# A change to a kernel

A Trainium2 kernel in raw Bass. Each change is traced through the code before it is run; then its result is given, and at the end why.

## The inputs

From the reference program:

~~~python
kernel_name = 'mk_cond_seq_d4_seqx_r8_38a781'
~~~

The reference program's inputs, by name, type and shape:

~~~text
x: float32 [32, 128, 144]
cond_1152: float32 [32, 144]
L0_cond_w_adaln: float32 [144, 864]
L0_cond_b_adaln: float32 [864]
L0_cond_w_qkv: float32 [144, 432]
L0_cond_b_qkv: float32 [432]
L0_cond_w_proj: float32 [144, 144]
L0_cond_b_proj: float32 [144]
L0_cond_w_gate: float32 [144, 4]
L0_cond_w1: float32 [4, 144, 576]
L0_cond_b1: float32 [4, 576]
L0_cond_w2: float32 [4, 576, 144]
L0_cond_b2: float32 [4, 144]
L1_cond_W_qkv: float32 [144, 432]
L1_cond_b_qkv: float32 [432]
L1_cond_W_proj: float32 [144, 144]
L1_cond_b_proj: float32 [144]
L1_cond_W_fc1: float32 [144, 576]
L1_cond_b_fc1: float32 [576]
L1_cond_W_fc2: float32 [576, 144]
L1_cond_b_fc2: float32 [144]
L1_cond_W_ada: float32 [144, 864]
L1_cond_b_ada: float32 [864]
L2_cond_g1: float32 [1]
L2_cond_g2: float32 [1]
L2_cond_qkv_w: float32 [432, 144]
L2_cond_qkv_b: float32 [432]
L2_cond_qg: float32 [1]
L2_cond_kg: float32 [1]
L2_cond_proj_w: float32 [144, 144]
L2_cond_proj_b: float32 [144]
L2_cond_fc1_w: float32 [576, 144]
L2_cond_fc1_b: float32 [576]
L2_cond_fc2_w: float32 [144, 576]
L2_cond_fc2_b: float32 [144]
L2_cond_ada_w: float32 [864, 144]
L2_cond_ada_b: float32 [864]
L3_cond_qkv_w: float32 [144, 432]
L3_cond_qkv_b: float32 [432]
L3_cond_proj_w: float32 [144, 144]
L3_cond_proj_b: float32 [144]
L3_cond_fc1_w: float32 [144, 576]
L3_cond_fc1_b: float32 [576]
L3_cond_fc2_w: float32 [576, 144]
L3_cond_fc2_b: float32 [144]
L3_cond_ada_w: float32 [144, 864]
L3_cond_ada_b: float32 [864]
~~~

## The kernel

This version passes the check below. Parts that the changes do not touch are left out, as marked.

~~~python
import math
from contextlib import ExitStack
from functools import partial
import concourse.bass as bass
from concourse import mybir
F32 = mybir.dt.float32
F32R = mybir.dt.float32r
BF16 = mybir.dt.bfloat16
I32 = mybir.dt.int32
ALU = mybir.AluOpType
ACT = mybir.ActivationFunctionType
AX = mybir.AxisListType
B, T, C = 32, 128, 144
H, D = 16, 9
HID = 576
E = 4
L = 4
G = 4
NG = B // G
TG = G * T
CM = 128
CR_CH = C - CM
REM = 4 * CR_CH + 2
# ... lines 24 to 26 left out
TB = T // H
# ... lines 28 to 31 left out
PAD = 128 - TAIL
VS = D + 1
VW = H * VS + 32
CR = 64
# ... lines 36 to 40 left out
UNITS = 8
AHEAD = 5
# ... lines 43 to 56 left out
def turned_at(l, g):
    return 16 * l + 3 + g if g < 7 else None
# ... lines 59 to 63 left out
def prepared_mlp(l, g):
    m, nxt = 16 * l + 8, 16 * l + 16
# ... lines 66 to 74 stand in the diff
    l, which, g = k // 16, k % 16 // 8, k % 8
# ... lines 76 to 78 left out
def build(nc, io):
    ctx = ExitStack()
    with ctx:
        def sb(name, shape, dt=F32):
            return ctx.enter_context(nc.sbuf_tensor(name, shape, dt))
        def sem(name):
            return ctx.enter_context(nc.semaphore(name))
        X = sb("X", [T, B, C])
        ident = sb("ident", [128, 128])
        maskb = sb("maskb", [TB, 2, T], BF16)
        identb = sb("identb", [128, 128], BF16)
        masks = sb("masks", [128, 2])
        gains = sb("gains", [128, 4])
        g12 = sb("g12", [128, 2])
        mhalf = sb("mhalf", [128, G])
        si = sb("si", [128, B])
        sir = sb("sir", [CR_CH + 1, B])
        wqkv = sb("wqkv", [CM, L, 3 * C])
        wproj = sb("wproj", [CM, L, C])
        wfc1_t = sb("wfc1", [CM, E * HID + PAD])
        wfc1 = wfc1_t[:, 0:E * HID].rearrange("p (e n) -> p e n", e=E)
        wfc2 = sb("wfc2", [128, E, KT, C])
        wgate = sb("wgate", [CM, E])
        rqkv = sb("rqkv", [REM, L, 3 * C], F32R)
        rproj = sb("rproj", [REM, L, C], F32R)
        rfc1_t = sb("rfc1", [REM, E * HID + PAD], F32R)
        rfc1 = rfc1_t[:, 0:E * HID].rearrange("p (e n) -> p e n", e=E)
        rgate = sb("rgate", [REM - 2, E], F32R)
        modm = sb("modm", [CM, L, 4, B])
        modr = sb("modr", [REM - 2, L, 4, B])
# ... lines 109 to 117 left out
        hr = sb("hr", [REM, 3, TG], F32R)
        parts = sb("parts", [QK_ROWS, 3, 3, TG], BF16)
# ... lines 120 to 122 left out
        negm = sb("negm", [T, G, 2, 64], BF16)
        mT = sb("mT", [128, G, T], BF16)
        pick = sb("pick", [128, 8, T], BF16)
        prob = sb("prob", [T, 4, 512])
        V = sb("V", [T, 3, G, VW])
        OT = sb("OT", [128, 2, 4, T])
# ... lines 129 to 133 left out
        onr = sb("onr", [REM, TG], F32R)
# ... lines 135 to 146 left out
        prob_f = prob[:].rearrange("p a n -> p (a n)")
        hid_f = hid[:].rearrange("p k t -> p (k t)")
        def by_token(n):
# ... lines 150 to 167 stand in the diff
        bank = [ctx.enter_context(nc.psum_tensor(f"bank{i}", [128, 512], F32)) for i in range(8)]
        qk_scr = nc.dram_tensor("qk_scr", [2, 2, 3, D, H, TG], BF16, kind="Internal").ap()
# ... lines 170 to 181 stand in the diff
        q_g = [sem("q_g0"), sem("q_g1")]
        s_ada, s_ht, s_hr, s_qk, s_qt = sem("s_ada"), sem("s_ht"), sem("s_hr"), sem("s_qk"), sem("s_qt")
        s_v, s_sm, s_mt, s_st, s_pv = sem("s_v"), sem("s_sm"), sem("s_mt"), sem("s_st"), sem("s_pv")
        s_otok, s_ont, s_onr, s_pj = sem("s_otok"), sem("s_ont"), sem("s_onr"), sem("s_pj")
        s_fc1, s_y, s_lg, s_vt = sem("s_fc1"), sem("s_y"), sem("s_lg"), sem("s_vt")
        a_si, a_gt, a_ht, a_p1, a_qt = sem("a_si"), sem("a_gt"), sem("a_ht"), sem("a_p1"), sem("a_qt")
        a_sq, a_exp, a_v, a_ot, a_ont = sem("a_sq"), sem("a_exp"), sem("a_v"), sem("a_ot"), sem("a_ont")
        a_gelu, a_ha, a_oa, a_vt = sem("a_gelu"), sem("a_ha"), sem("a_oa"), sem("a_vt")
        d_set, d_wa, d_ws, d_mod, d_stat = sem("d_set"), sem("d_wa"), sem("d_ws"), sem("d_mod"), sem("d_stat")
        d_mv, d_hm, d_hr, d_rep = sem("d_mv"), sem("d_hm"), sem("d_hr"), sem("d_rep")
        d_r1, d_sm, d_mt, d_rec = sem("d_r1"), sem("d_sm"), sem("d_mt"), sem("d_rec")
        d_on, d_onr, d_gate, d_ss = sem("d_on"), sem("d_onr"), sem("d_gate"), sem("d_ss")
        d_nw, d_qn, d_top, d_cw, d_y = sem("d_nw"), sem("d_qn"), sem("d_top"), sem("d_cw"), sem("d_y")
# ... lines 195 to 200 stand in the diff
            chunks += [("qkv", l), ("proj", l)]
        NEAR = 2
        EARLY = len(chunks)
# ... lines 204 to 208 left out
        def staged(i):
            return i % NST if i < EARLY else i - EARLY
# ... lines 211 to 219 left out
        y_base = [8 * sum(Y_OF[:l]) for l in range(L + 1)]
        def operand(l, side, n, U, s, i):
# ... lines 222 to 226 left out
            at = (G * c + b) * TG
# ... lines 228 to 273 stand in the diff
                sp.dma_start(wfc1[:, at, :], w1[0:CM, :]).then_inc(done, 16)
                sp.dma_start(wfc2[:, at, 0:KT - 1, :], w2[0:128 * (KT - 1), :].rearrange("(k p) c -> p k c", p=128)) \
# ... lines 276 to 294 stand in the diff
                sp.dma_start(gbuf[:, i1 % 2, :, :].rearrange("t b c -> t (b c)"),
                             gate_scr[l, w, G * g:G * g + G, :].rearrange("b c -> (b c)").unsqueeze(0)
                             .to_broadcast([T, G * C])).then_inc(q_g[i1 % 2], 16)
            def write_parts(l, n):
# ... lines 299 to 302 left out
                for m in range(3):
# ... lines 304 to 306 left out
                    for side in range(2):
# ... lines 308 to 316 left out
                        for part in range(3):
                            sp.dma_start(tok_scr[p, side, :, :, part, a:b].rearrange("c b d h w -> (d h) (c b) w"),
# ... lines 319 to 328 stand in the diff
                    sp.wait_ge(s_v, CR + 2 * 26)
# ... lines 330 to 352 left out
            def masks_in():
                sp.wait_ge(s_st, CR + 16 * 24)
                sp.wait_ge(s_sm, CR + 16 * 24)
                for r in range(3):
                    for s in range(2):
                        for side in range(2):
                            row = 64 * s + KS
                            sp.dma_start(qk[row:row + TB, side, r].rearrange("r h t -> r (h t)")
                                         .rearrange("r (x t) -> r x t", t=T),
                                         maskb[:, side, :].unsqueeze(1).to_broadcast([TB, 8 * G, T])) \
                                .then_inc(q_mask, 16)
# ... lines 364 to 374 stand in the diff
                for g in range(8):
                    if g < 6:
                        write_parts(l, n0 + g + 2)
                        read_parts(l, n0 + g + 2)
# ... lines 379 to 389 stand in the diff
                    masks_in()
                for g in range(8):
# ... lines 392 to 401 left out
                    if l == 3:
# ... lines 403 to 409 stand in the diff
            sp.wait_ge(q_out, 16 * NG)
# ... lines 411 to 437 stand in the diff
                for b in range(G):
                    mm = pe.transpose(bank[o][:, T * b:T * b + T], xn[:, i % 2, b, 0:CM], ident[:])
                mm.then_inc(s_ht, 1)
# ... lines 441 to 450 left out
            def q_and_k(l, n, m, o):
                out = bank[o][0:QK_ROWS, :]
                if l == 2:
                    pe.wait_ge(d_qn, CR + 8 * (n - 16) + (8 if m else 4))
                    qs, _ = by_token(n)
                    for b in range(G):
                        mm = pe.transpose(out[:, T * b:T * b + T], qs[:, b, QK_ROWS * m:QK_ROWS * m + QK_ROWS], ident[:])
                    mm.then_inc(s_qk, 1)
                    return
                k = 16 * l + n % 8
                cols = slice(QK_ROWS * m, QK_ROWS * m + QK_ROWS)
                wait_normed(k)
                h, r = hT[:, slot_of(k), :], hr[:, slot_of(k), :]
                if l == 3:
                    h, r = (x.rearrange("c (b i y z) -> c y b i z", b=G, i=TB, y=4) for x in (h, r))
                pe.matmul(out, wqkv[:, l, cols], h, start=True, stop=False)
                pe.matmul(out, rqkv[:, l, cols], r, start=False, stop=True).then_inc(s_qk, 1)
# ... lines 468 to 497 left out
            def scores_for_max(l, U):
                n = U // UNITS
                pe.wait_ge(d_sm, CR + 2 * U)
                if U % UNITS == 0:
                    for s in range(2):
                        pe.wait_ge(q_r[n % 3][s], fetched(n))
                for i in range(4):
                    for s in range(2):
                        mm = pe.matmul(bank[s][:, T * i:T * i + T], operand(l, 0, n, U, s, i),
                                       operand(l, 1, n, U, s, i), start=True, stop=True)
                        if i == 3:
                            mm.then_inc(s_sm, 1)
# ... lines 510 to 550 left out
            def on_rem(n, o):
                pe.wait_ge(g_ox, CR + n + 1)
                for b in range(G):
# ... lines 554 to 559 stand in the diff
                    out, at = bank[o][:, C * (b % 2):C * (b % 2) + C], slice(T * b, T * b + T)
                    pe.matmul(out, OnT[:, at], wproj[:, l, :], start=True, stop=False)
                    mm = pe.matmul(out, onr[:, at], rproj[:, l, :], start=False, stop=True)
# ... lines 563 to 605 stand in the diff
                    pe.wait_ge(d_hm, CR + 4 * (NTH[m0 + 2] + 1))
                start_layer(l)
                for g in range(8):
                    n, m = n0 + g, m0 + g
                    new = turned_at(l, g)
                    for u in range(UNITS):
                        U = UNITS * n + u
# ... lines 613 to 728 left out
            def mlp(l):
# ... lines 730 to 832 left out
                def after_seq(g, b):
# ... lines 834 to 837 left out
                    if l == 1 and g in (4, 6):
                        n = N + (g - 4) // 2
                        o = 7 - b % 2
                        if b == 0:
                            pe.wait_ge(d_hm, CR + 4 * (NTH[first_of] + 1))
                        elif b == 1:
                            pe.wait_ge(a_ht, CR + 4 * (NTH[first_of] + 1))
# ... lines 845 to 850 stand in the diff
# ... lines 851 to 859 left out
                for g in range(8):
# ... lines 861 to 864 left out
                    for e in range(E if l == 0 else 1):
                        f0 = fc1_base[l] + FC1_OF[l] * g + KT * e
                        for t in range(KT):
                            first(e, f0, h, (t,))
                            if e == 0:
# ... lines 870 to 876 stand in the diff
                            project(l, N - 1, 1, 7)
                if l == 1:
                    pe.wait_ge(d_hm, CR + 4 * (NTH[M + 2] + 1))
# ... lines 880 to 882 left out
                    for b in range(G):
                        if b < 2:
                            pe.wait_ge(d_r1, CR + 3 * (N + 1) + 2 + b)
# ... lines 886 to 895 stand in the diff
        @block.scalar
        def _(act):
            for x in (a_si, a_gt, a_ht, a_p1, a_qt, a_sq, a_exp, a_v, a_ot, a_ont, a_gelu, a_ha, a_oa,
                      a_vt):
                act.sem_inc(x, CR)
# ... lines 901 to 906 stand in the diff
                                   scale=modm[:, l, 2 * w + 1, at:at + 1], bias=modm[:, l, 2 * w, at:at + 1]) \
                        .then_inc(a_ht, 1)
# ... lines 909 to 962 left out
            def out_rem(n, o):
                act.wait_ge(s_onr, CR + n + 1)
                act.wait_ge(d_onr, CR + n)
                act.activation(ohi[:], bank[o][0:REM - 2, :], ACT.Copy).then_inc(a_oa, 1)
# ... lines 967 to 986 stand in the diff
                    n, m = n0 + g, m0 + g
                    new = turned_at(l, g)
                    q0 = 2 if l == 2 else 0
                    for u in range(UNITS):
                        U = UNITS * n + u
# ... lines 992 to 1018 left out
            def mlp(l):
# ... lines 1020 to 1068 left out
                if l == 1:
                    part1(N + 1, 1, 7)
                    part1(N + 1, 2, 6)
# ... lines 1072 to 1093 stand in the diff
                n = WIDTH[what]
                rows = REM - 2 if what == "gate" else REM
                if i < EARLY:
                    dve.wait_ge(q_st[i % NST],
                                sum((16 if chunks[x][0] == "gate" else 32) for x in range(i % NST, i + 1, NST)))
                else:
                    dve.wait_ge(q_late[i - EARLY], 32)
                st = stage[0:rows, staged(i), 0:n]
                out = rgate[:] if what == "gate" else SPLIT[what][:, slot(what, k), :]
                dve.wait_ge(d_ws, CR + (i if i < EARLY else i + 1))
                dve.tensor_copy(wtmp[0:rows, 0:n], st).then_inc(d_wa, 1)
                dve.wait_ge(d_wa, CR + i + 1)
                dve.scalar_tensor_tensor(out, wtmp[0:rows, 0:n].bitcast(F32), masks[0:rows, 1:2], st,
                                         ALU.mult, ALU.add).then_inc(d_ws, 1)
# ... lines 1108 to 1110 left out
            def stats(k, seqs=range(G)):
                i, g = NTH[k], k % 8
                if k >= 8:
                    dve.wait_ge(g_x, CR + 2 * (k - 7))
                dve.wait_ge(d_mv, CR + 4 * i)
                for b in seqs:
                    dve.bn_stats(stat[:, b, :], X[:, G * g + b, :]).then_inc(d_stat, 1)
                if i >= 2:
                    dve.wait_ge(*normal(ORDER[i - 2]))
                for b in seqs:
                    dve.wait_ge(d_stat, CR + 4 * i + b + 1)
                    dve.bn_aggr(mv[:, i % 2, b, :], stat[:, b, :]).then_inc(d_mv, 1)
            def normalise(k):
                i, l, g = NTH[k], k // 16, k % 8
                p = i % 2
                dve.wait_ge(g_rs, CR + i + 1)
                dve.wait_ge(d_mv, CR + 4 * (i + 1))
                dve.wait_ge(s_hr, CR + i - 1)
                dve.wait_ge(s_ht, CR + i - 1)
                for b in range(G):
                    x = X[:, G * g + b, :]
                    if l == 2:
                        dve.tensor_scalar(xn[:, p, b, :], x, rstd[:, p, b:b + 1], None, ALU.mult).then_inc(d_xn, 1)
                    else:
                        dve.tensor_scalar(xn[:, p, b, :], x, mv[:, p, b, 0:1], rstd[:, p, b:b + 1],
                                          ALU.subtract, ALU.mult).then_inc(d_xn, 1)
# ... lines 1137 to 1193 left out
            def head_max(l, U, s):
                n, u = U // UNITS, U % UNITS
                b = u // 2
                dve.wait_ge(s_sm, CR + 2 * U + s + 1)
                if u % 2 == 0 and s == 0:
                    dve.wait_ge(s_mt, CR + U // 2 - 3)
                dve.tensor_reduce(negm[:, b, s, 4 * (u % 2):4 * (u % 2) + 4],
                                  bank[s][:].rearrange("q (h k) -> q h k", k=T),
                                  AX.X, ALU.max, negate=True).then_inc(d_sm, 1)
# ... lines 1203 to 1228 left out
                return bank[o][:, 0:2 * C].rearrange("t (b c) -> t b c", b=2)
# ... lines 1230 to 1255 stand in the diff
                    n, m = n0 + g, m0 + g
                    new = turned_at(l, g)
                    nxt = turned_at(l, g + 1) if g < 6 else 16 * l + 8 + g - 4
                    q0 = 2 if l == 2 else 0
                    for u in range(UNITS):
                        U = UNITS * n + u
# ... lines 1262 to 1324 left out
            def mlp(l):
                m0, N = 16 * l + 8, 8 * l + 8
                def experts(g, e, q):
# ... lines 1328 to 1331 left out
                    for b in (2 * q, 2 * q + 1):
                        y = bank[4 + q][:, C * (b % 2):C * (b % 2) + C]
                        w = cw[:, b, e:e + 1]
                        if e == 0:
                            ins = dve.tensor_scalar(acc[:, b, :], y, w, None, ALU.mult)
# ... lines 1337 to 1342 stand in the diff
                        normed(4 * N - 1)
# ... lines 1344 to 1370 left out
                    if g == 0:
                        for q in range(2):
                            dve.wait_ge(s_pj, CR + 2 * N - 1 + q)
# ... lines 1374 to 1382 stand in the diff
                        gated(i1, q, acc[:, 2 * q:2 * q + 2, :] if l == 0 else pair_of(4 + q))
                if l == 1:
                    rest1(N + 1, 1, 7)
# ... lines 1386 to 1432 stand in the diff
            for l in range(1, L):
# ... lines 1434 to 1436 left out
        def _(pool):
            for x in (g_zero, g_set, g_ra, g_rb, g_rc, g_rd, g_rs, g_xn, g_xr, g_p2, g_p3, g_x, g_ew, g_ox):
                pool.sem_inc(x, CR)
            def prepare(k):
                factor(k)
                rows(k)
                copies(k)
# ... lines 1444 to 1479 left out
            def copies(k):
                i = NTH[k]
                p = i % 2
                pool.wait_ge(*normal(k))
                pool.wait_ge(s_hr, CR + i - 1)
                pool.tensor_copy(xr[:, p], xn[:, p, :, CM:C].unsqueeze(2).to_broadcast([T, G, 4, CR_CH])).then_inc(g_xr, 1)
# ... lines 1486 to 1496 left out
            def add_to_x(i1):
                g = i1 % 8
                for q in range(2):
                    pool.wait_ge(d_gate, CR + 2 * i1 + q + 1)
                    x = X[:, G * g + 2 * q:G * g + 2 * q + 2, :]
                    pool.tensor_tensor(x, x, gx[:, q, :, :], ALU.add).then_inc(g_x, 1)
# ... lines 1503 to 1514 stand in the diff
                    prepare(3)
# ... lines 1516 to 1562 left out
# ... lines 1563 to 1569 stand in the diff
class Inputs:
    pass
def kernel(**inputs):
# ... lines 1573 to 1577 left out
    def put(name, a):
        a = np.ascontiguousarray(a)
        arrays["in_" + name] = a
        return nc.dram_tensor("in_" + name, list(a.shape), F32, kind="ExternalInput").ap()
# ... lines 1582 to 1584 left out
    io = Inputs()
    io.x = given("x")
    io.cT = given("cond_1152", turned=True)
    io.ident = put("ident", np.eye(128, dtype=np.float32))
    masks = np.zeros((128, 2), np.float32)
    masks[CR_CH:2 * CR_CH, 0] = masks[3 * CR_CH:4 * CR_CH, 0] = -1.0
    masks[2 * CR_CH:4 * CR_CH, 1] = masks[REM - 1, 1] = -1.0
    io.masks = put("masks", masks)
    own = np.arange(T)[None, :] // 4 % TB == np.arange(TB)[:, None]
    io.block_mask = put("block_mask", np.stack([np.where(own, 0.0, MASK), own], axis=1).astype(np.float32))
    io.gains = [given("L2_cond_" + x) for x in ("g1", "g2", "qg", "kg")]
    ada = [("L0_cond_w_adaln", "L0_cond_b_adaln"), ("L1_cond_W_ada", "L1_cond_b_ada"),
           ("L2_cond_ada_w", "L2_cond_ada_b"), ("L3_cond_ada_w", "L3_cond_ada_b")]
# ... lines 1598 to 1616 left out
    ada, qkv, proj = pairs(ada, 2), qkv_pairs(qkv), pairs(proj, 2)
# ... lines 1618 to 1622 left out
    io.ada_w, io.ada_b = [w for w, _ in ada], [b for _, b in ada]
    io.qkv_w, io.proj_w = [w for w, _ in qkv], [w for w, _ in proj]
    io.gate_w = given("L0_cond_w_gate")
    def rest(what, k):
        if what == "gate":
            return io.gate_w[CM:C, :], None
        w, b = {"qkv": qkv, "proj": proj, "fc1": fc1}[what][k]
        return w[CM:C, :], b
    io.rest = rest
    io.mlp = lambda k: (fc1[k][0], fc2[k][0], fc2[k][1])
    io.out = nc.dram_tensor("out", [B, T, C], F32, kind="ExternalOutput").ap()
# ... lines 1634 to 1636 left out
~~~

## The check

Each version is built for the chip and then run in the instruction-level simulator with its race detector on. The run must end, and the outputs must be finite and agree with the reference within bounds. A version can fail by a data race, a semaphore race, a deadlock, NaN or inf, wrong values, a read of memory that it has not written, or a refusal by the build. The simulator fills memory that was never written with NaN and refuses most reads of bytes that still belong to an earlier tile.

## Change 1, to the kernel above

~~~diff
--- before.py
+++ after.py
@@ -66,9 +66,9 @@
     if l == L - 1:
         return {1: [m + 4], 2: [m + 5], 3: [m + 6], 4: [m + 7]}.get(g, [])
     return {0: [], 1: [m + 4], 2: [nxt], 3: [m + 5], 4: [m + 6, nxt + 1], 5: [m + 7], 6: [nxt + 2], 7: [nxt + 3]}[g]
-BY_POOL = [k for l in range(L) for k in ([0, 1, 2, 3] if l == 0 else []) + [turned_at(l, g) for g in range(1, 7)]
+BY_POOL = [k for l in range(L) for k in ([3] if l == 0 else []) + [turned_at(l, g) for g in range(1, 7)]
            + [16 * l + 10, 16 * l + 11]]
-BY_DVE = [k for l in range(L) for g in range(8) for k in prepared_mlp(l, g)]
+BY_DVE = [0, 1, 2] + [k for l in range(L) for g in range(8) for k in prepared_mlp(l, g)]
 NTH_POOL = {k: i for i, k in enumerate(BY_POOL)}
 NTH_DVE = {k: i for i, k in enumerate(BY_DVE)}
 def slot_of(k):
@@ -150,18 +150,21 @@
             room = prob_f if n < 18 else hid_f
             return (room[:, 0:G * 2 * C].rearrange("t (b n) -> t b n", b=G),
                     room[:, G * 2 * C:(G + 2) * 2 * C].rearrange("t (b n) -> t b n", b=2))
-        maskf = prob_f[0:TB, 0:2 * T].rearrange("p (a t) -> p a t", a=2)
+        wfc2_f = wfc2[:].rearrange("p e k c -> p (e k c)")
+        maskf = wfc2_f[0:TB, L * C:L * C + 2 * T].rearrange("p (a t) -> p a t", a=2)
+        gsb = wfc2_f[0:2 * B, 0:L * C].rearrange("b (l n) -> b l n", l=L)
         vt = [wfc1[0:TOK_V[0], E - 1, 0:TG], wfc2[0:TOK_V[1], E - 1].rearrange("p k c -> p (k c)")[:, 0:TG]]
         rt = wfc2[:, E - 1].rearrange("p k c -> p (k c)")[:, TG:TG + G * 2 * H].rearrange("t (b h) -> t b h", b=G)
         def turned_v(n):
             room = qk[0:G * D, n - 24, 2].rearrange("p h t -> p (h t)").bitcast(F32) if n < 26 else hid_f[0:G * D]
             return room[:, 0:H * T]
-        gsb = parts[0:B].rearrange("p m a t -> p (m a t)").bitcast(F32)[:, 0:L * 2 * C].rearrange("b (l n) -> b l n", l=L)
         qk_f = qk[:].rearrange("p a r h t -> p (a r h t)").bitcast(F32)
-        ada = qk_f[:, 0:L * 6 * C].rearrange("p (l n) -> p l n", l=L)
-        adar = qk_f[0:CR_CH + 1, L * 6 * C:2 * L * 6 * C].rearrange("p (l n) -> p l n", l=L)
-        ada4 = qk_f[:, 2 * L * 6 * C:2 * L * 6 * C + 2 * 2 * 4 * 4 * CR_CH] \
-            .rearrange("p (a k n) -> p a k n", a=4, k=4)
+        at1, at2 = 4 * TG, 16 * TG
+        ada = qk_f[:, at1:at1 + L * 6 * C].rearrange("p (l n) -> p l n", l=L)
+        adar = qk_f[0:CR_CH + 1, at2:at2 + L * 6 * C].rearrange("p (l n) -> p l n", l=L)
+        mods_m = qk_f[0:2 * B, at1 + L * 6 * C:at1 + L * 6 * C + 2 * CM].rearrange("b (s c) -> b s c", s=2)
+        mods_r = qk_f[0:2 * B, at2 + L * 6 * C:at2 + L * 6 * C + 2 * (REM - 2)] \
+            .rearrange("b (s k c) -> b s k c", s=2, c=CR_CH)
         NST = 3
         wtmp = hid_f[0:REM, NST * HID:NST * HID + HID].bitcast(F32R)
         stage = hid_f[0:REM, 0:NST * HID].rearrange("p (s n) -> p s n", s=NST)
@@ -170,12 +173,14 @@
         tok_scr = nc.dram_tensor("tok_scr", [2, 2, 4, G, 3, D, H, 32], BF16, kind="Internal").ap()
         v_scr = nc.dram_tensor("v_scr", [2, 4, G, D, H, 32], F32, kind="Internal").ap()
         gate_scr = nc.dram_tensor("gate_scr", [L, 2, B, C], F32, kind="Internal").ap()
-        q_c, q_x0, q_x1, q_w0 = sem("q_c"), sem("q_x0"), sem("q_x1"), sem("q_w0")
+        q_si, q_id, q_c, q_w0 = sem("q_si"), sem("q_id"), sem("q_c"), sem("q_w0")
+        q_wp = sem("q_wp")
+        q_x, q_x3 = [sem(f"q_x{i}") for i in range(3)], sem("q_x3")
         q_ada = [sem(f"q_ada{l}") for l in range(L)]
         q_w1 = sem("q_w1")
         q_st = [sem(f"q_st{i}") for i in range(NST)]
         q_late, q_w2 = [sem(f"q_late{i}") for i in range(L - 1)], sem("q_w2")
-        q_gs, q_out = sem("q_gs"), sem("q_out")
+        q_gs, q_out = [sem(f"q_gs{l}") for l in range(L)], sem("q_out")
         q_w = sem("q_w")
         q_r = [[sem(f"q_r{r}{s}") for s in range(2)] for r in range(3)]
         q_vw, q_vr, q_mask = sem("q_vw"), sem("q_vr"), sem("q_mask")
@@ -195,6 +200,7 @@
         g_zero, g_set, g_ra, g_rb, g_rc = sem("g_zero"), sem("g_set"), sem("g_ra"), sem("g_rb"), sem("g_rc")
         g_rd, g_rs, g_xn, g_xr, g_p2, g_p3 = sem("g_rd"), sem("g_rs"), sem("g_xn"), sem("g_xr"), sem("g_p2"), sem("g_p3")
         g_x, g_ew, g_ox, d_xn = sem("g_x"), sem("g_ew"), sem("g_ox"), sem("d_xn")
+        s_mod, d_ms = sem("s_mod"), sem("d_ms")
         block = ctx.enter_context(nc.Block())
         chunks = [("qkv", 0), ("proj", 0), ("gate", 0)] + [("fc1", L - 1 + e) for e in range(E)]
         for l in range(1, L):
@@ -228,46 +234,35 @@
             return tile.rearrange("r h t -> r (h t)")[:, at + i:at + TG:4]
         @block.sync
         def _(sp):
-            def load_chunk(i):
+            def load_chunk(i, q=sp):
                 what, k = chunks[i]
                 n = WIDTH[what]
                 done = q_st[i % NST] if i < EARLY else q_late[i - EARLY]
                 if NST <= i < EARLY:
                     sp.wait_ge(d_ws, CR + i - NST + 1)
                 src, bias = io.rest(what, k)
-                sp.dma_start(stage[0:4 * CR_CH, staged(i), 0:n], src.unsqueeze(0).to_broadcast([4, CR_CH, n])) \
+                q.dma_start(stage[0:4 * CR_CH, staged(i), 0:n], src.unsqueeze(0).to_broadcast([4, CR_CH, n])) \
                     .then_inc(done, 16)
                 if bias is not None:
-                    sp.dma_start(stage[4 * CR_CH:REM, staged(i), 0:n], bias.unsqueeze(0).to_broadcast([2, n])) \
+                    q.dma_start(stage[4 * CR_CH:REM, staged(i), 0:n], bias.unsqueeze(0).to_broadcast([2, n])) \
                         .then_inc(done, 16)
-            sp.dma_start(si[:], io.cT[0:CM]).then_inc(q_c, 16)
-            sp.wait_ge(d_set, CR + 1)
-            sp.dma_start(sir[0:CR_CH], io.cT[CM:C]).then_inc(q_c, 16)
-            sp.dma_start(ident[:], io.ident).then_inc(q_c, 16)
-            sp.dma_start(masks[:], io.masks).then_inc(q_c, 16)
-            sp.dma_start(maskf, io.block_mask).then_inc(q_c, 16)
-            for i, a in enumerate(io.gains):
-                sp.dma_start(gains[:, i:i + 1], a.unsqueeze(0).to_broadcast([128, 1])).then_inc(q_c, 16)
-            sp.dma_start(ada[:, 0, :], io.ada_w[0][0:CM, :]).then_inc(q_ada[0], 16)
-            sp.dma_start(adar[0:CR_CH, 0, :], io.ada_w[0][CM:C, :]).then_inc(q_ada[0], 16)
-            sp.dma_start(adar[CR_CH:CR_CH + 1, 0, :], io.ada_b[0].unsqueeze(0)).then_inc(q_ada[0], 16)
-            xv = io.x.rearrange("b t c -> t b c")
-            sp.dma_start(X[:, 0:2 * G, :], xv[:, 0:2 * G, :]).then_inc(q_x0, 16)
-            sp.dma_start(wqkv[:, 0, :], io.qkv_w[0][0:CM, :]).then_inc(q_w0, 16)
-            sp.dma_start(wproj[:, 0, :], io.proj_w[0][0:CM, :]).then_inc(q_w0, 16)
-            for i in range(NEAR):
-                load_chunk(i)
-            for l in range(1, L):
+            def load_ada(l):
                 sp.dma_start(ada[:, l, :], io.ada_w[l][0:CM, :]).then_inc(q_ada[l], 16)
                 sp.dma_start(adar[0:CR_CH, l, :], io.ada_w[l][CM:C, :]).then_inc(q_ada[l], 16)
                 sp.dma_start(adar[CR_CH:CR_CH + 1, l, :], io.ada_b[l].unsqueeze(0)).then_inc(q_ada[l], 16)
-            sp.dma_start(X[:, 2 * G:B, :], xv[:, 2 * G:B, :]).then_inc(q_x1, 16)
-            for l in range(L):
+            def save_gates(l):
                 sp.wait_ge(a_gt, CR + l + 1)
-                sp.dma_start(gate_scr[l].rearrange("w b c -> b w c"), gsb[:, l, :].rearrange("b (w c) -> b w c", w=2)) \
-                    .then_inc(q_gs, 16)
-            for i in range(NEAR, NST + NEAR):
-                load_chunk(i)
+                sp.dma_start(gate_scr[l].rearrange("w b c -> (w b) c"), gsb[:, l, :]).then_inc(q_gs[l], 16)
+            xv = io.x.rearrange("b t c -> t b c")
+            load_ada(0)
+            sp.dma_start(X[:, 0:G, :], xv[:, 0:G, :]).then_inc(q_x[0], 16)
+            load_chunk(0)
+            sp.dma_start(wqkv[:, 0, :], io.qkv_w[0][0:CM, :]).then_inc(q_w0, 16)
+            sp.dma_start(X[:, G:2 * G, :], xv[:, G:2 * G, :]).then_inc(q_x[1], 16)
+            load_ada(1)
+            sp.dma_start(X[:, 2 * G:3 * G, :], xv[:, 2 * G:3 * G, :]).then_inc(q_x[2], 16)
+            load_ada(2)
+            load_ada(3)
             def load_mlp(k, done):
                 w1, w2, b2 = io.mlp(k)
                 at = slot("fc1", k)
@@ -276,19 +271,21 @@
                     .then_inc(done, 16)
                 sp.dma_start(wfc2[0:TAIL, at, KT - 1, :], w2[128 * (KT - 1):HID, :]).then_inc(done, 16)
                 sp.dma_start(wfc2[TAIL:TAIL + 1, at, KT - 1, :], b2.unsqueeze(0)).then_inc(done, 16)
-            def far_weights():
-                for l in range(1, L):
-                    sp.dma_start(wqkv[:, l, :], io.qkv_w[l][0:CM, :]).then_inc(q_w1, 16)
-                    sp.dma_start(wproj[:, l, :], io.proj_w[l][0:CM, :]).then_inc(q_w1, 16)
-                sp.dma_start(wgate[:], io.gate_w[0:CM, :]).then_inc(q_w1, 16)
-                for e in range(E):
-                    load_mlp(L - 1 + e, q_w1)
-            def late_weights():
-                sp.wait_ge(s_y, CR + y_base[1])
-                for i in range(EARLY, len(chunks)):
-                    load_chunk(i)
-                for l in range(1, L):
-                    load_mlp(l - 1, q_w2)
+            def far_weights(g):
+                if g < E:
+                    load_mlp(L - 1 + g, q_w1)
+                if 0 < g < L:
+                    sp.dma_start(wqkv[:, g, :], io.qkv_w[g][0:CM, :]).then_inc(q_w1, 16)
+                    sp.dma_start(wproj[:, g, :], io.proj_w[g][0:CM, :]).then_inc(q_w1, 16)
+                if g == 0:
+                    sp.dma_start(wgate[:], io.gate_w[0:CM, :]).then_inc(q_w1, 16)
+            def late_weights(g):
+                if g == 0:
+                    sp.wait_ge(s_y, CR + y_base[1])
+                    for i in range(EARLY, len(chunks)):
+                        load_chunk(i)
+                if g % 2 and g // 2 < L - 1:
+                    load_mlp(g // 2, q_w2)
             def load_gates(i1):
                 l, w, g = i1 // 16, i1 % 16 // 8, i1 % 8
                 sp.wait_ge(d_gate, CR + 2 * i1 - 2)
@@ -319,10 +316,10 @@
                                          src[:, part].rearrange("r (a w) -> r a w", w=32)).then_inc(q_w, 16)
             def read_parts(l, n):
                 p, r = n % 2, n % 3
-                if n < 3:
+                if 1 <= n < 3:
                     sp.wait_ge(d_mod, CR + L)
-                    sp.wait_ge(s_ada, CR + L)
-                else:
+                    sp.wait_ge(s_mod, CR + L)
+                if n >= 3:
                     sp.wait_ge(s_st, CR + 16 * (n - 2))
                     sp.wait_ge(s_sm, CR + 16 * (n - 2))
                 if n == 26:
@@ -364,11 +361,19 @@
             def attention(l):
                 n0, m0 = 8 * l, 16 * l
                 if l == 0:
-                    sp.wait_ge(q_gs, 16 * L)
+                    write_parts(0, 0)
+                    read_parts(0, 0)
+                    for i in range(L):
+                        save_gates(i)
+                    write_parts(0, 1)
+                    read_parts(0, 1)
+                    sp.wait_ge(q_gs[0], 16)
                     load_gates(0)
-                    for n in range(2):
-                        write_parts(0, n)
-                        read_parts(0, n)
+                    sp.dma_start(X[:, 3 * G:B, :], xv[:, 3 * G:B, :]).then_inc(q_x3, 16)
+                    for i in range(NEAR, NST + NEAR):
+                        load_chunk(i)
+                    for i in range(1, L):
+                        sp.wait_ge(q_gs[i], 16)
                 if l == 2:
                     write_parts(l, n0 + 1)
                     read_parts(l, n0 + 1)
@@ -379,11 +384,13 @@
                         if l == 3:
                             turn_values(n0 + g + 2)
                     load_gates(m0 + g + 1)
+                    if l == 0 and g < 5:
+                        far_weights(g)
                     if l == 0 and 1 <= g <= 4:
                         for i in range(3 + 2 * g, 5 + 2 * g):
                             load_chunk(i)
-                    if l == 1 and g == 0:
-                        late_weights()
+                    if l == 1:
+                        late_weights(g)
             def mlp(l):
                 m0, n = 16 * l + 8, 8 * l + 8
                 if l == 2:
@@ -403,7 +410,6 @@
                         sp.wait_ge(g_x, CR + 2 * (m0 + g + 1))
                         sp.dma_start(io.out.rearrange("b t c -> t b c")[:, G * g:G * g + G, :], X[:, G * g:G * g + G, :]) \
                             .then_inc(q_out, 16)
-            far_weights()
             for l in range(L):
                 attention(l)
                 mlp(l)
@@ -411,27 +417,28 @@
         @block.tensor
         def _(pe):
             for x in (s_ada, s_ht, s_hr, s_qk, s_qt, s_v, s_sm, s_mt, s_st, s_pv, s_otok, s_ont, s_onr, s_pj, s_fc1,
-                      s_y, s_lg, s_vt):
+                      s_y, s_lg, s_vt, s_mod):
                 pe.sem_inc(x, CR)
             def layer_mods(l):
                 pe.wait_ge(q_ada[l], 48)
-                pe.wait_ge(d_rep, CR + l + 1)
-                if l >= 2:
-                    pe.wait_ge(d_mod, CR + l - 1)
-                    pe.wait_ge(a_gt, CR + l - 1)
-                o = 3 * (l % 2)
-                for k, col in enumerate((0, C, 3 * C, 4 * C)):
-                    pe.matmul(bank[o][:, B * k:B * k + B], ada[:, l, col:col + CM], si[:], start=True, stop=False)
-                    pe.matmul(bank[o][:, B * k:B * k + B], adar[:, l, col:col + CM], sir[:], start=False, stop=True)
-                for k in range(4):
-                    out = bank[o + 1][0:REM - 2, B * k:B * k + B]
-                    pe.matmul(out, ada4[:, 2 * (l % 2), k, :], si[:], start=True, stop=False)
-                    pe.matmul(out, ada4[0:CR_CH + 1, 2 * (l % 2) + 1, k, :], sir[:], start=False, stop=True)
-                for k, col in enumerate((2 * C, 5 * C)):
-                    pe.matmul(bank[o + 2][0:B, C * k:C * k + C], si[:], ada[:, l, col:col + C], start=True, stop=False)
-                    mm = pe.matmul(bank[o + 2][0:B, C * k:C * k + C], sir[:], adar[:, l, col:col + C],
-                                   start=False, stop=True)
+                if l:
+                    pe.wait_ge(d_ms, CR + l)
+                    pe.wait_ge(a_gt, CR + l)
+                for w in range(2):
+                    out, cols = bank[7][B * w:B * w + B, 0:3 * C], slice(3 * C * w, 3 * C * w + 3 * C)
+                    pe.matmul(out, si[:], ada[:, l, cols], start=True, stop=False)
+                    mm = pe.matmul(out, sir[:], adar[:, l, cols], start=False, stop=True)
                 mm.then_inc(s_ada, 1)
+            def turn_mods(l):
+                pe.wait_ge(d_ms, CR + l + 1)
+                if l:
+                    pe.wait_ge(d_mod, CR + l)
+                for s in range(2):
+                    pe.transpose(bank[4][:, 2 * B * s:2 * B * s + 2 * B], mods_m[:, s, :], ident[0:2 * B, 0:2 * B])
+                for s in range(2):
+                    mm = pe.transpose(bank[4][0:REM - 2, 2 * B * (s + 2):2 * B * (s + 3)],
+                                      mods_r[:, s].rearrange("b k c -> b (k c)"), ident[0:2 * B, 0:2 * B])
+                mm.then_inc(s_mod, 1)
             def t_main(k, o):
                 i = NTH[k]
                 pe.wait_ge(*normal(k))
@@ -554,6 +561,9 @@
                     mm = pe.transpose(bank[o][0:REM - 2, T * b:T * b + T], Onr[:, b].rearrange("t r c -> t (r c)"), ident[:])
                 mm.then_inc(s_onr, 1)
             def project(l, n, q, o):
+                if n == 0:
+                    pe.wait_ge(q_wp, 16)
+                    pe.wait_ge(d_ws, CR + NEAR)
                 pe.wait_ge(a_ont, CR + n + 1)
                 pe.wait_ge(d_onr, CR + n + 1)
                 for b in (2 * q, 2 * q + 1):
@@ -563,43 +573,50 @@
                 mm.then_inc(s_pj, 1)
             def start_layer(l):
                 U0 = 64 * l
-                if l == 1:
-                    pe.wait_ge(d_top, CR + 2 * 8)
-                if l == 3:
-                    pe.wait_ge(q_mask, 16 * 12)
                 for i in range(AHEAD):
-                    scores_for_max(l, U0 + i)
+                    if l in (0, 2):
+                        scores_for_max(l, U0 + i)
                     if i in (2, 4):
                         turn_max((U0 + i) // 2 - 1)
                 scores(l, U0)
             def attention(l):
                 n0, m0, last = 8 * l, 16 * l, 64 * l + 64
                 if l == 0:
-                    pe.wait_ge(q_w0, 32)
-                    pe.wait_ge(d_ws, CR + NEAR)
-                    pe.wait_ge(d_mod, CR + L)
-                    pe.wait_ge(a_gt, CR + L)
+                    layer_mods(0)
+                    turn_mods(0)
                     t_rem(0, 5)
                     t_main(0, 6)
-                    q_and_k(l, 0, 0, 0)
-                    q_and_k(l, 0, 1, 1)
-                    q_and_k(l, 0, 2, 2)
-                    pe.wait_ge(d_hm, CR + 4)
+                    pe.wait_ge(q_w0, 16)
+                    pe.wait_ge(d_ws, CR + 1)
+                    pe.wait_ge(d_set, CR + 2)
+                    for m in range(3):
+                        q_and_k(l, 0, m, m)
+                    layer_mods(1)
                     t_rem(1, 5)
                     t_main(1, 6)
+                    pe.wait_ge(d_mod, CR + 1)
                     values(l, 0, 0, 3)
                     values(l, 0, 1, 4)
-                    pe.wait_ge(d_r1, CR + 3)
                     for m in range(3):
+                        pe.wait_ge(d_r1, CR + m + 1)
                         q_and_k(l, 1, m, m)
+                    pe.wait_ge(a_v, CR + 2)
+                    turn_mods(1)
+                    layer_mods(2)
                     pe.wait_ge(d_hm, CR + 8)
                     t_rem(2, 5)
+                    pe.wait_ge(a_ht, CR + 8)
                     t_main(2, 6)
-                    pe.wait_ge(a_v, CR + 2)
+                    turn_mods(2)
+                    layer_mods(3)
+                    turn_mods(3)
+                    pe.wait_ge(d_mod, CR + 4)
                     values(l, 1, 0, 3)
                     values(l, 1, 1, 4)
                     pe.wait_ge(d_r1, CR + 6)
                     pe.wait_ge(a_v, CR + 4)
+                    pe.wait_ge(a_gt, CR + L)
+                    pe.wait_ge(d_set, CR + 3)
                 elif l == 2:
                     pe.wait_ge(a_qt, CR + 4 * 3)
                 else:
@@ -845,6 +862,14 @@
                         else:
                             pe.wait_ge(a_qt, CR + 4 * (n - 16) + b - 1)
                         q_and_k_by_token(n, b, o)
+                    if l in (0, 2) and g == 7:
+                        if b == 0 and l == 0:
+                            pe.wait_ge(d_top, CR + 2 * 8)
+                        if b == 0 and l == 2:
+                            pe.wait_ge(q_mask, 16 * 12)
+                        scores_for_max(l + 1, UNITS * N + b)
+                        if b == 3:
+                            scores_for_max(l + 1, UNITS * N + 4)
                     if l == 1 and g in (5, 7) and b == 3:
                         pe.wait_ge(a_ht, CR + 4 * (NTH[M + (g - 3) // 2] + 1))
                         q_and_k(2, N + (g - 5) // 2, 0, 6)
@@ -870,7 +895,7 @@
                                 after_tile(g, t)
                         for b in range(G):
                             second(e, g, f0, b)
-                            if e == 0:
+                            if e == (E - 1 if l == 0 and g == 7 else 0):
                                 after_seq(g, b)
                         if g == 0 and e == 0:
                             project(l, N - 1, 0, 6)
@@ -886,10 +911,8 @@
                         else:
                             pe.wait_ge(a_qt, CR + 4 * (N + 2 - 16) + b - 1)
                         q_and_k_by_token(N + 2, b, 7 - b % 2)
-            pe.wait_ge(q_c, 16 * 9)
             pe.wait_ge(a_si, CR + 2)
-            for l in range(L):
-                layer_mods(l)
+            pe.wait_ge(q_id, 16 * 2)
             for l in range(L):
                 attention(l)
                 mlp(l)
@@ -901,6 +924,8 @@
             def mod_main(k, o, seqs=range(G)):
                 l, w, g = k // 16, k % 16 // 8, k % 8
                 act.wait_ge(s_ht, CR + NTH[k] + 1)
+                if k == 0:
+                    act.wait_ge(d_mod, CR + 1)
                 for b in seqs:
                     at = G * g + b
                     act.activation(hT[:, slot_of(k), T * b:T * b + T], bank[o][:, T * b:T * b + T], ACT.Identity,
@@ -967,20 +992,25 @@
             def attention(l):
                 n0, m0, last = 8 * l, 16 * l, 64 * l + 64
                 if l == 0:
+                    gates(0)
                     mod_main(0, 6)
                     round_rem(0)
                     for m in range(3):
                         part1(0, m, m)
+                    gates(1)
                     mod_main(1, 6)
                     round_rem(1)
                     values_out(0, 0, 0, 3)
                     values_out(0, 0, 1, 4)
                     for m in range(3):
                         part1(1, m, m)
+                    gates(2)
                     mod_main(2, 6)
                     round_rem(2)
+                    gates(3)
                     values_out(0, 1, 0, 3)
                     values_out(0, 1, 1, 4)
+                    act.wait_ge(d_mod, CR + L)
                 for s in range(2):
                     weights(l, 64 * l, s)
                 for g in range(8):
@@ -1072,22 +1102,32 @@
                     act.wait_ge(s_y, CR + y_base[2])
                     for b in range(G):
                         head_squares(N + 2, b, 7 - b % 2)
-            act.wait_ge(q_c, 16 * 9)
+            def gates(l):
+                act.wait_ge(d_ms, CR + l + 1)
+                act.activation(gsb[:, l, :], bank[7][0:2 * B, 2 * C:3 * C], ACT.Tanh if l == 2 else ACT.Copy) \
+                    .then_inc(a_gt, 1)
+            act.dma_start(si[:], io.cT[0:CM]).then_inc(q_si, 16)
+            act.dma_start(ident[:], io.ident).then_inc(q_id, 16)
+            act.wait_ge(d_set, CR + 1)
+            act.dma_start(sir[0:CR_CH], io.cT[CM:C]).then_inc(q_si, 16)
+            act.dma_start(masks[:], io.masks).then_inc(q_id, 16)
+            act.wait_ge(q_si, 16 * 2)
             act.activation(si[:], si[:], ACT.Silu).then_inc(a_si, 1)
             act.activation(sir[0:CR_CH], sir[0:CR_CH], ACT.Silu).then_inc(a_si, 1)
-            for l in range(L):
-                act.wait_ge(s_ada, CR + l + 1)
-                act.activation(gsb[:, l, :], bank[3 * (l % 2) + 2][0:B, 0:2 * C], ACT.Tanh if l == 2 else ACT.Copy) \
-                    .then_inc(a_gt, 1)
-            act.wait_ge(d_mod, CR + L)
-            act.wait_ge(q_gs, 16 * L)
+            src, bias = io.rest(*chunks[1])
+            act.dma_start(stage[0:4 * CR_CH, 1, 0:C], src.unsqueeze(0).to_broadcast([4, CR_CH, C])).then_inc(q_st[1], 16)
+            act.dma_start(stage[4 * CR_CH:REM, 1, 0:C], bias.unsqueeze(0).to_broadcast([2, C])).then_inc(q_st[1], 16)
+            act.dma_start(wproj[:, 0, :], io.proj_w[0][0:CM, :]).then_inc(q_wp, 16)
+            act.dma_start(maskf, io.block_mask).then_inc(q_c, 16)
+            for i, a in enumerate(io.gains):
+                act.dma_start(gains[:, i:i + 1], a.unsqueeze(0).to_broadcast([128, 1])).then_inc(q_c, 16)
             for l in range(L):
                 attention(l)
                 mlp(l)
         @block.vector
         def _(dve):
             for x in (d_set, d_wa, d_ws, d_mod, d_stat, d_mv, d_hm, d_hr, d_r1, d_sm, d_mt, d_rec, d_on, d_onr, d_gate,
-                      d_ss, d_nw, d_qn, d_top, d_cw, d_y, d_rep, d_xn):
+                      d_ss, d_nw, d_qn, d_top, d_cw, d_y, d_rep, d_xn, d_ms):
                 dve.sem_inc(x, CR)
             def split_chunk(i):
                 what, k = chunks[i]
@@ -1230,26 +1270,45 @@
             def attention(l):
                 n0, m0, last = 8 * l, 16 * l, 64 * l + 64
                 if l == 0:
+                    dve.wait_ge(q_x[0], 16)
                     stats(0)
+                    mods_out(0)
+                    dve.wait_ge(q_id, 16 * 2)
+                    split_chunk(0)
+                    normalise(0)
+                    take_mods(0)
+                    dve.wait_ge(q_x[1], 16)
                     stats(1)
                     mod_rem(0, 5)
                     split_rem(0)
-                    stats(2)
+                    normalise(1)
                     for m in range(3):
                         rest1(0, m, m)
+                    mods_out(1)
                     mod_rem(1, 5)
                     split_rem(1)
+                    dve.wait_ge(q_x[2], 16)
+                    stats(2)
+                    normalise(2)
                     for m in range(3):
                         rest1(1, m, m)
+                    take_mods(1)
+                    mods_out(2)
                     mod_rem(2, 5)
                     split_rem(2)
-                    dve.wait_ge(q_x1, 16)
+                    take_mods(2)
+                    mods_out(3)
+                    set_up()
+                    take_mods(3)
+                    split_chunk(1)
+                    dve.wait_ge(q_x3, 16)
                     stats(3)
                 if l == 1:
                     dve.wait_ge(d_gate, CR + 2 * m0)
                 for U in range(64 * l, 64 * l + AHEAD):
-                    for s in range(2):
-                        head_max(l, U, s)
+                    if l in (0, 2):
+                        for s in range(2):
+                            head_max(l, U, s)
                     if U % 2 == 0 and U > 64 * l:
                         max_out(U // 2 - 1)
                 for g in range(8):
@@ -1337,6 +1396,10 @@
                         else:
                             ins = dve.scalar_tensor_tensor(acc[:, b, :], y, w, acc[:, b, :], ALU.mult, ALU.add)
                     ins.then_inc(d_y, 1)
+                def first_maxima():
+                    for U in range(UNITS * N, UNITS * N + AHEAD):
+                        for s in range(2):
+                            head_max(l + 1, U, s)
                 for g in range(8):
                     i1 = m0 + g
                     if g == 0:
@@ -1374,9 +1437,13 @@
                             gated(m0 - 1, q, pair_of(6 + q))
                     if l == 0:
                         for e in range(1, E):
+                            if g == 7 and e == E - 1:
+                                first_maxima()
                             for q in range(2):
                                 experts(g, e, q)
                         dve.wait_ge(d_y, CR + Y_OF[0] * (g + 1))
+                    if l == 2 and g == 7:
+                        first_maxima()
                     for q in range(2):
                         if l:
                             dve.wait_ge(s_y, CR + y_base[l] + 2 * g + q + 1)
@@ -1386,47 +1453,36 @@
                     rest1(N + 1, 2, 6)
                     head_sums(N + 2)
                     head_factors(N + 2)
-            def replicate(l):
-                dve.wait_ge(q_ada[l], 48)
-                dve.wait_ge(s_ada, CR + l - 1)
-                for a, src in ((0, ada[:, l, :]), (1, adar[:, l, :])):
-                    rows = src.shape[0]
-                    src = src.rearrange("p (w s c) -> p w s c", w=2, s=3)
-                    for w in range(2):
-                        out = ada4[0:rows, 2 * (l % 2) + a, 2 * w:2 * w + 2, :].rearrange("p s (r c) -> p s r c", r=4)
-                        ins = dve.tensor_copy(out, src[:, w, 0:2, CM:C].unsqueeze(2).to_broadcast([rows, 2, 4, CR_CH]))
-                ins.then_inc(d_rep, 1)
+            def mods_out(l):
+                dve.wait_ge(s_ada, CR + l + 1)
+                if l:
+                    dve.wait_ge(s_mod, CR + l)
+                src = bank[7][0:2 * B, 0:2 * C].rearrange("b (s c) -> b s c", s=2)
+                dve.tensor_copy(mods_m, src[:, :, 0:CM])
+                dve.tensor_copy(mods_r, src[:, :, CM:C].unsqueeze(2).to_broadcast([2 * B, 2, 4, CR_CH])).then_inc(d_ms, 1)
             def take_mods(l):
-                o = 3 * (l % 2)
-                dve.wait_ge(s_ada, CR + l + 1)
-                for out, src in ((modm[:, l], bank[o][:, 0:4 * B]), (modr[:, l], bank[o + 1][0:REM - 2, 0:4 * B])):
+                dve.wait_ge(s_mod, CR + l + 1)
+                for out, src in ((modm[:, l], bank[4][:, 0:4 * B]), (modr[:, l], bank[4][0:REM - 2, 4 * B:8 * B])):
                     out = out.rearrange("c (w s) b -> c w s b", s=2)
-                    src = src.rearrange("c (w s b) -> c w s b", s=2, b=B)
+                    src = src.rearrange("c (s w b) -> c w s b", s=2, b=B)
                     dve.tensor_copy(out[:, :, 0, :], src[:, :, 0, :])
                     ins = dve.tensor_scalar(out[:, :, 1, :], src[:, :, 1, :], 1.0, None, ALU.add)
                 ins.then_inc(d_mod, 1)
+            def set_up():
+                dve.tensor_copy(identb[:], ident[:])
+                for r in (0, 64):
+                    dve.tensor_copy(pick[r:r + 64], ident[r:r + 64, r:r + 8].unsqueeze(2).to_broadcast([64, 8, T]))
+                dve.memset(negm[:], 0.0)
+                dve.memset(onr[REM - 2:REM].bitcast(F32), 1.0)
+                dve.memset(wfc1_t[:, E * HID:E * HID + PAD], 0.0)
+                dve.memset(rfc1_t[:, E * HID:E * HID + PAD].bitcast(F32), 0.0)
+                dve.wait_ge(q_c, 16 * 5)
+                dve.tensor_copy(maskb[:], maskf)
+                dve.tensor_scalar(g12[:], gains[:, 0:2], float(C) ** 0.5, None, ALU.mult).then_inc(d_set, 1)
+                dve.wait_ge(d_set, CR + 3)
+            dve.memset(mhalf[:], -0.5)
             dve.memset(sir[:], 1.0).then_inc(d_set, 1)
-            dve.memset(mhalf[:], -0.5)
-            dve.memset(wfc1_t[:, E * HID:E * HID + PAD], 0.0)
-            dve.memset(rfc1_t[:, E * HID:E * HID + PAD].bitcast(F32), 0.0)
-            dve.memset(hr[REM - 2:REM].bitcast(F32), 1.0)
-            dve.memset(onr[REM - 2:REM].bitcast(F32), 1.0)
-            dve.wait_ge(q_c, 16 * 9)
-            dve.tensor_copy(identb[:], ident[:])
-            for r in (0, 64):
-                dve.tensor_copy(pick[r:r + 64], ident[r:r + 64, r:r + 8].unsqueeze(2).to_broadcast([64, 8, T]))
-            dve.memset(negm[:], 0.0)
-            dve.tensor_copy(maskb[:], maskf)
-            dve.tensor_scalar(g12[:], gains[:, 0:2], float(C) ** 0.5, None, ALU.mult).then_inc(d_set, 1)
-            replicate(0)
-            for i in range(NEAR):
-                split_chunk(i)
-            for l in range(L):
-                if l + 1 < L:
-                    replicate(l + 1)
-                take_mods(l)
-            dve.wait_ge(d_mod, CR + L)
-            dve.wait_ge(q_x0, 16)
+            dve.memset(hr[REM - 2:REM].bitcast(F32), 1.0).then_inc(d_set, 1)
             attention(0)
             ones_row(EARLY)
             mlp(0)
@@ -1503,12 +1559,14 @@
             def attention(l):
                 n0, m0 = 8 * l, 16 * l
                 if l == 0:
-                    prepare(0)
-                    prepare(1)
+                    for k in range(2):
+                        factor(k)
+                        copies(k)
                     pool.wait_ge(g_xr, CR + 2)
                     for m in range(3):
                         parts23(0, m)
-                    prepare(2)
+                    factor(2)
+                    copies(2)
                     pool.wait_ge(g_xr, CR + 3)
                     for m in range(3):
                         parts23(1, m)
@@ -1563,7 +1621,7 @@
             ones = V[:].rearrange("t p b v -> t (p b) v")[:, :, 0:H * VS].rearrange("t a (h e) -> t a h e", e=VS)
             pool.memset(ones[:, :, :, D], 1.0).then_inc(g_set, 1)
             pool.wait_ge(g_set, CR + 1)
-            pool.wait_ge(d_set, CR + 2)
+            pool.wait_ge(d_set, CR + 1)
             for l in range(L):
                 attention(l)
                 mlp(l)
~~~

### Trace

1. Inventory in diff order.
- BY_POOL/BY_DVE: normalisations 0, 1, 2 move from Pool to Vector.
- Views: `maskf` and `gsb` now lie in `wfc2`. `ada` and `adar` move to `at1`, `at2` in `qk`. `mods_m` and `mods_r` are new and `ada4` goes.
- Semaphores: q_si, q_id, q_wp, q_x[3], q_x3, q_gs[L], s_mod, d_ms.
- Sync: loads reordered, `save_gates`, `far_weights(g)`, `late_weights(g)`; `read_parts(0,0)` loses its wait.
- Tensor: `layer_mods` in bank 7, `turn_mods` in bank 4, `project` waits, layer starts interleaved, and the first maxima of layers 1 and 3 move into the preceding mlp.
- Scalar: `gates`, constant DMAs on its own queue.
- Vector: `mods_out`, `take_mods`, `set_up`, `first_maxima`.
- Pool: prologue without `rows`, and the d_set wait lowered to CR+1.

2. Does `ada` overlap qk ring slot 0, which `read_parts(0,0)` fills without waiting? `masks_in` views one (side, r) block as 8*G runs of T, so 4096 bf16, which is 2048 fp32 = 4*TG. Side 0 r 0 is words 0..2047 and side 1 r 0 is 6144..8191. `ada` is 2048..5503 and `mods_m` 5504..5759, below 6144. `adar` is 8192..11647 and `mods_r` 11648..11775, below 12288. Slot 0 is free. For n=1 and 2 the waits d_mod CR+4 and s_mod CR+4 cover all readers of `ada`, since s_mod 4 needs d_ms 4, which needs s_ada 4.

3. `gsb` is words 0..575 of `wfc2` on 64 rows, and `maskf` is 576..831 on 8 rows. `far_weights(0)` and `(1)` load over wfc2. Before them Sync has waited on q_gs[0..3] ≥ 16, so the gates are saved. The mask is read in `set_up`, which ends with `dve.wait_ge(d_set, CR + 3)` ahead of `take_mods(3)`. `read_parts(0,1)` waits for d_mod CR+4. Both old contents are dead before the first load.

4. Shapes of the new modulation path. `layer_mods` writes rows 32w..32w+31, columns 0..431 of bank 7, two separate quadrants, so the starting flag of w=1 leaves w=0 alone; the Trainium skill's PSUM page gives the cleared region as bank × written quadrants. `mods_out` takes 2C columns as (s, c), shift and scale, and `gates` takes 2C..3C. `turn_mods` puts (s, w b) in 64-column blocks: 0, 64 for the main rows, 128, 192 for the remainder. `take_mods` reads "c (s w b)" from 0..127 and 128..255. These agree. The stored gates are (w b) rows of `gate_scr[l]`. Values agree with the old layout.

5. Bank conflicts on 7 and 4. `gates(l)` waits for d_ms CR+l+1, so Scalar reads after Vector. `layer_mods(l)` waits for d_ms and a_gt CR+l. `mods_out(l)` waits s_mod CR+l before rewriting `mods_m`. In bank 4, values of sequence group 0 come after d_mod CR+1; `turn_mods(1)` after a_v CR+2; group 1's values after d_mod CR+4. Bank 7's later users follow `pe.wait_ge(a_gt, CR + L)`. No pair is loose.

6. Banks 5 and 6: the wait d_hm CR+4 before `t_rem(1, 5)` is gone. `q_and_k(0, m)` runs earlier on Tensor and calls `wait_normed(0)`, whose body is left out; its operands hT and hr exist only after both evacuations, and the old code put no other wait before `t_main(1, 6)`. Then d_hm CR+8 and a_ht CR+8 guard k=2.

7. Is there a cycle in the prologue? Vector: stats(0), mods_out(0) needs s_ada 1, split 0, normalise(0) needs factor(0), take_mods(0) needs s_mod 1, which needs d_ms 1. Rest1(0) needs Scalar part1, placed after gates(0), which needs d_ms 1 only. mods_out(1) needs layer_mods(1), after q_and_k(0), all fed already. normalise(2) needs Pool's factor(2), which follows parts23(0), fed by rest1(0). take_mods(1) needs turn_mods(1), after a_v 2 and d_ms 2. mods_out(2) needs layer_mods(2), with a_gt 2. take_mods(2) needs turn_mods(2), after t_main(2) with normal(2). mods_out(3) needs a_gt 3 from gates(2), which precedes it. take_mods(3) follows. Sync blocks in `save_gates(3)` on a_gt 4 from gates(3), which needs d_ms 4; nothing on that chain needs `write_parts(0,1)`. The chain runs out without a circle.

8. Sync then loads X from 3G, and chunks 2, 3, 4. Chunk 4 waits d_ws CR+2, and `split_chunk(1)` stands before `dve.wait_ge(q_x3, 16)`. Chunk 1 arrives from Scalar's queue, q_st[1] = 32 as split_chunk expects; chunk 4 raises it to 64 only after that split. The shared counts q_si 32, q_id 32, q_c 80 are each awaited in full.

9. `take_mods(0)` feeds `mod_rem(0, 5)` on the same engine, and the Trainium skill's Vector page says that a same-engine read after write needs a semaphore or an intervening op. The old d_mod wait is gone. Between them `stats(1)` issues four bn_stats and waits d_stat for them, and those instructions come after take_mods on a strict FIFO. That covers it.

10. Initial fills. hr rows 64..65 give d_set 2, awaited by Tensor before q_and_k. `mhalf` is filled ahead of sir's increment, so Pool's CR+1 suffices for it. `sir` row 16 reaches Tensor through d_set 1, the Scalar load and a_si. identb, pick, onr are behind d_set CR+3. wproj is behind q_wp. `normalise` overwrites xn after s_hr and s_ht CR+i-1, and rstd reuse goes through stats(2)'s wait on normal(0).

11. First maxima, l=0, g=7: U=64..67 after second(b), and 68 at b=3, issued at e=3. The wait d_sm CR+128 is met by layer 0. U=65 needs head_max of 64. Vector runs `first_maxima` after experts of e=2, which frees banks 4 and 5 for e=3, so neither engine waits on the other's later work. head_max wants s_mt CR+29, 30, 31, and layer 0 gave 32. d_top CR+16 and q_mask 192 are awaited at b=0. In the attention both sides skip exactly these units with `if l in (0, 2)`.

12. Banks 0 and 1 at that point: `scores_for_max` waits for d_sm CR + 2 * U, and at l=0, b=0 the wait d_top CR+16 comes before it; the mlp's own uses of these banks are left out. The moved `after_seq` may hold other work in unseen lines, as may the fetch of n=8 on Sync; printed branches for l=0 show nothing else. Late weights keep the s_y wait on the same queue, and the far-weight DMA total is unchanged at 16+6+1 transfers; the reader's threshold on q_w1 is not printed.

13. Weighing: no fault was met in the printed lines. The riskiest new access is the weight load over `gsb` and `maskf` in wfc2, closed by the q_gs waits and `dve.wait_ge(d_set, CR + 3)` before d_mod CR+4. The remaining risk is a hang around `after_seq` at g=7. The forecast is a pass.

Verdict before the run: it passes the check (chance of passing: 75 in 100).

### Result

The version passed the check. It also gave the right result on a Trainium2 chip.

## Why change 1 passed

A near version failed with a semaphore race:

~~~text
SemaphoreRace: DVE (I-22246) waits for semaphore $102 q_c >= 16, which can be met by Activation (I-17915) (incremented it to 16) and also by Activation (I-17926) (incremented it to 96): on hardware the wait may pass after either.
~~~

From that version to this one (the hunks that bear on the fault; 3 others are left out):

~~~diff
--- before.py
+++ after.py
@@ -913,5 +913,5 @@
                         q_and_k_by_token(N + 2, b, 7 - b % 2)
             pe.wait_ge(a_si, CR + 2)
-            pe.wait_ge(q_id, 16)
+            pe.wait_ge(q_id, 16 * 2)
             for l in range(L):
                 attention(l)
@@ -1111,5 +1111,5 @@
             act.wait_ge(d_set, CR + 1)
             act.dma_start(sir[0:CR_CH], io.cT[CM:C]).then_inc(q_si, 16)
-            act.dma_start(masks[:], io.masks).then_inc(q_c, 16)
+            act.dma_start(masks[:], io.masks).then_inc(q_id, 16)
             act.wait_ge(q_si, 16 * 2)
             act.activation(si[:], si[:], ACT.Silu).then_inc(a_si, 1)
@@ -1274,5 +1274,5 @@
                     stats(0)
                     mods_out(0)
-                    dve.wait_ge(q_c, 16)
+                    dve.wait_ge(q_id, 16 * 2)
                     split_chunk(0)
                     normalise(0)
@@ -1473,5 +1477,5 @@
                 dve.memset(wfc1_t[:, E * HID:E * HID + PAD], 0.0)
                 dve.memset(rfc1_t[:, E * HID:E * HID + PAD].bitcast(F32), 0.0)
-                dve.wait_ge(q_c, 16 * 6)
+                dve.wait_ge(q_c, 16 * 5)
                 dve.tensor_copy(maskb[:], maskf)
                 dve.tensor_scalar(g12[:], gains[:, 0:2], float(C) ** 0.5, None, ALU.mult).then_inc(d_set, 1)
~~~

The weak place is the counting of small constant loads that finish in any order on Scalar's DMA queue. In the passing version `masks` counts on `q_id` with `ident`. Two loads give 32, and both readers wait `16 * 2`. `q_c` is left with `maskf` and four gains, 80, awaited once as `16 * 5`.

In the near version `masks` was the first of six loads on `q_c`, total 96, and Vector waited `dve.wait_ge(q_c, 16)` before `split_chunk(0)`, which reads `masks`. The message names that wait, met by an increment to 16 (I-17915, likely `masks`) and by one to 96 (I-17926, likely the last gain). A full count can be met in only one way; a partial one cannot say which load landed, unless the loads it does not count are ordered after the wait or after the loads it counts. The message says that on hardware the wait may pass after either increment, and the Trainium skill's DMA page agrees that completion is not FIFO per issuing engine and that shared semaphores mislead.

The three other differing hunks are not printed. Two more orders in the passing version matter. `act.wait_ge(d_ms, CR + l + 1)` keeps Scalar off bank 7 while Vector reads it. `first_maxima()` before the last expert avoids a likely hang: scores for U=65 need a `head_max` that would otherwise stand behind experts whose products Tensor has not issued.

The trace in hindsight. Step 8 decides it against the near version's fault: "q_si 32, q_id 32, q_c 80 are each awaited in full". Recounted: two loads, two loads, five loads. Step 5 holds the bank 7 order and step 11 the order of `first_maxima`. Its counts stand: U 64 to 68, `d_sm` CR+128, `s_mt` CR+29 to CR+31 against 32.



Step 3 rests on the left-out `slot`, step 6 on `wait_normed`, step 9 on the body of `mod_rem`, and step 12 on unseen `after_seq` lines and the fetch of n=8. The result settles the doubted hang around `after_seq` at g=7, and on the chip too. Step 13 ranked the `wfc2` overlay above the semaphore counts, where the near version broke.

To carry over. When start-up loads are regrouped so that one can be used early, recount each DMA semaphore and see that every wait asks for the full sum of all loads on it that are ordered neither after the wait nor after the loads it counts, later ones in the queue included, or that the early load has its own semaphore.
